# A change to a kernel

A Trainium2 kernel in Tile. Each change is traced through the code before it is run; then its result is given, and at the end why.

## The inputs

From the reference program:

~~~python
kernel_name = 'mk_adaln_d1_jaxref_r4_a8c630'
_drawn_inputs = setup_inputs
def setup_inputs(seed: int=0):
    np.random.seed(seed)
    _w = jnp.asarray
    def _L0_attn_setup():
        import jax, jax.numpy as jnp
        import numpy as np
        B, S, DIM = (2, 512, 256)
        H, DH = (16, 64)
        WIN = 128
        key = jax.random.key(seed)
        k1, k2, k3 = jax.random.split(key, 3)
        x = jax.random.normal(k1, (B, S, DIM), dtype=jnp.float32)
        Wqkv = jax.random.normal(k2, (DIM, 3 * H * DH), dtype=jnp.float32) * DIM ** (-0.5)
        Wout = jax.random.normal(k3, (H * DH, DIM), dtype=jnp.float32) * (H * DH) ** (-0.5)
        return {'x': x, 'Wqkv': Wqkv, 'Wout': Wout}
    _L0_attn_in = _L0_attn_setup()
    def _L0_ffn_setup():
        import math
        import jax, jax.numpy as jnp
        import numpy as np
        B, L, D, FF, E, K = (4, 512, 256, 1024, 8, 2)
        CAPACITY_FACTOR = 1.25
        T = B * L
        CAP = math.ceil(CAPACITY_FACTOR * T * K / E)
        key = jax.random.key(seed)
        ks = jax.random.split(key, 7)
        return {'h': jax.random.normal(ks[0], (B, L, D), dtype=jnp.float32), 'gate_w': 0.02 * jax.random.normal(ks[1], (E, D), dtype=jnp.float32), 'gate_b': jnp.zeros((E,), dtype=jnp.float32), 'W1': 0.02 * jax.random.normal(ks[2], (E, D, FF), dtype=jnp.float32), 'b1': jnp.zeros((E, FF), dtype=jnp.float32), 'W2': 0.02 * jax.random.normal(ks[3], (E, FF, D), dtype=jnp.float32), 'b2': jnp.zeros((E, D), dtype=jnp.float32)}
    _L0_ffn_in = _L0_ffn_setup()
    _L0_c = _w((lambda *s: np.random.randn(*s).astype(np.float32) * 0.05)(2, 256))
    _L0_wmod = _w((lambda *s: np.random.randn(*s).astype(np.float32) * 0.05)(256, 6 * 256) * 256 ** (-0.5))
    _d = {'L0_attn_x': _L0_attn_in['x'], 'L0_attn_Wqkv': _L0_attn_in['Wqkv'], 'L0_attn_Wout': _L0_attn_in['Wout'], 'L0_ffn_gate_w': _L0_ffn_in['gate_w'], 'L0_ffn_gate_b': _L0_ffn_in['gate_b'], 'L0_ffn_W1': _L0_ffn_in['W1'], 'L0_ffn_b1': _L0_ffn_in['b1'], 'L0_ffn_W2': _L0_ffn_in['W2'], 'L0_ffn_b2': _L0_ffn_in['b2'], 'L0_c': _L0_c, 'L0_wmod': _L0_wmod}
    _x0 = _d['L0_attn_x']
    _d['L0_attn_x'] = jax.random.normal(jax.random.fold_in(jax.random.key(seed), 1), (2, 2048, 256), dtype=_x0.dtype)
    del _x0
    return _d
def setup_inputs(seed=0):
    import zlib
    import numpy as np
    out = dict(_drawn_inputs(seed))
    spreads = {'L0_ffn_gate_b': (0.0, 0.8), 'L0_ffn_b1': (0.0, 0.8), 'L0_ffn_b2': (0.0, 0.8)}
    factors = {'L0_ffn_gate_w': 5.811, 'L0_ffn_W1': 7.522, 'L0_ffn_W2': 6.024}
    for name, (base, spread) in spreads.items():
        noise = np.random.default_rng([zlib.crc32(name.encode()), seed]).standard_normal(out[name].shape)
        drawn = base * np.exp(spread * noise) if base else spread * noise
        out[name] = jnp.asarray(drawn.astype(out[name].dtype))
    for name, factor in factors.items():
        out[name] = (out[name] * factor).astype(out[name].dtype)
    return out
~~~

## The kernel

This version passes the check below. Parts that the changes do not touch are left out, as marked.

~~~python
from contextlib import ExitStack
import concourse.bass as bass
import concourse.tile as tile
from concourse import mybir
from concourse._compat import with_exitstack
from concourse.masks import make_identity
FP = mybir.dt.float32
FR = mybir.dt.float32r
I32 = mybir.dt.int32
AF = mybir.ActivationFunctionType
ALU = mybir.AluOpType
AX = mybir.AxisListType
PSUM = bass.MemoryType.PSUM
DRAM = bass.MemoryType.DRAM
P = 128
EPS = 1e-5
MASKED = -1e30
LOG_TINY = -87.33654
BIG = 3.0e38
@with_exitstack
def adaln_block_kernel(
    ctx: ExitStack,
# ... lines 23 to 35 left out
):
    nc = tc.nc
    B, S, D = x.shape
    DH = 64
    H = wqkv.shape[1] // 3 // DH
    HD = H * DH
    E, _, FF = w1.shape
    CAP = 640
    KC = 2
    NSLOT = E * CAP
    T = B * S
    NT = T // P
    ND = D // P
    NP = H // 2
    NF = FF // P
    NB = CAP // P
    SBT = 2
    NG = NT // SBT
    GPB = S // P // SBT
    TS = SBT * P
    LOW = NB - SBT
    LATE = E * SBT * P
    QSCALE = DH ** -0.5
    ROW = D + 8
    TOK = D
    WGT = D + 2
    xf = x.rearrange("b s d -> (b s) d")
    of = out.rearrange("b s d -> (b s) d")
    dram = ctx.enter_context(tc.tile_pool(name="dram", bufs=1, space=DRAM))
    xbuf = [dram.tile([NSLOT, ROW], FP, name=f"xbuf{k}", tag=f"xbuf{k}") for k in range(KC)]
    const = ctx.enter_context(tc.tile_pool(name="const", bufs=1))
    bigw = ctx.enter_context(tc.tile_pool(name="bigw", bufs=1))
    stage = ctx.enter_context(tc.tile_pool(name="stage", bufs=2))
    ps = ctx.enter_context(tc.tile_pool(name="ps", bufs=2, space=PSUM))
    def bank(name):
        return ps.tile([P, 512], FP, tag="bank", name=name)
    ident = const.tile([P, P], FP, name="ident")
    rows = const.tile([P, B, 4, D], FP, name="rows")
    rowd = dram.tile([B, 4, D], FP, name="rowd", tag="rowd")
    b1T = const.tile([P, E * NF], FP, name="b1T")
    tri = const.tile([P, P], FP, name="tri")
    ones = const.tile([P, P], FP, name="ones")
    gwT = const.tile([P, ND, E], FP, name="gwT")
    gbias = const.tile([P, E], FP, name="gbias")
    rev = const.tile([P, E], FP, name="rev")
    pref = const.tile([P, NT + 1, KC, E], FP, name="pref")
    tokid = const.tile([P, NT], I32, name="tokid")
    eps = const.tile([P, SBT], FP, name="eps")
    mhalf = const.tile([P, SBT], FP, name="mhalf")
    xp = ctx.enter_context(tc.tile_pool(name="xp", bufs=4))
    cl = ctx.enter_context(tc.tile_pool(name="close", bufs=2))
    small = ctx.enter_context(tc.tile_pool(name="small", bufs=3))
    def split(hi, lo, raw, scale=None):
        if scale is None:
            nc.scalar.copy(hi, raw)
            nc.vector.tensor_tensor(lo, raw, hi, ALU.subtract)
        else:
            nc.scalar.mul(hi, raw, scale)
            nc.vector.scalar_tensor_tensor(lo, raw, scale, hi, ALU.mult, ALU.subtract)
    def load_split(hi, lo, src, shape, name, scale=None):
        raw = stage.tile(shape, FP, tag="raw", name=f"raw_{name}")
        nc.sync.dma_start(out=raw, in_=src)
        split(hi, lo, raw, scale)
    def load_expert(e, pool, tag):
        w = pool.tile([P, 2, ND * FF + NF * D], FR, tag=tag, name=f"we_{e}", bufs=1)
        wa = w[:, :, 0 : ND * FF].rearrange("p a (k f) -> p a k f", k=ND)
        wb = w[:, :, ND * FF :].rearrange("p a (k d) -> p a k d", k=NF)
        for i in range(2):
            s = slice(i * FF // 2, (i + 1) * FF // 2)
            load_split(
                wa[:, 0, :, s], wa[:, 1, :, s], w1[e, :, s].rearrange("(k p) f -> p k f", p=P),
                [P, ND, FF // 2], f"w1_{e}_{i}",
            )
        for i in range(2):
            s = slice(i * NF // 2, (i + 1) * NF // 2)
            load_split(
                wb[:, 0, s, :], wb[:, 1, s, :],
                w2[e, i * FF // 2 : (i + 1) * FF // 2, :].rearrange("(k p) d -> p k d", p=P),
                [P, NF // 2, D], f"w2_{e}_{i}",
            )
        return wa, wb
    attn = ExitStack()
    aw = attn.enter_context(tc.tile_pool(name="attn_w", bufs=1))
    wq = bigw.tile([P, 2, ND, 3 * HD], FR, tag="big", name="wq")
    wo = aw.tile([P, 2, NP, D], FR, name="wo")
    mask = aw.tile([P, 2, 2 * P], FP, name="mask")
    kr = aw.tile([P, 2, NP, 2 * SBT, P], FR, name="kr")
    cols = aw.tile([P, 2, ND, B], FP, name="cols")
    def load_x(g):
        xg = xp.tile([P, SBT, D], FP, tag="x", name=f"x_{g}")
        nc.sync.dma_start(
            out=xg, in_=xf[g * TS : (g + 1) * TS, :].rearrange("(t p) d -> p t d", p=P)
        )
        return xg
    xs = {}
    with tc.tile_pool(name="setup", bufs=1) as sp:
        cr = sp.tile([B * ND, P], FP, name="cr")
        nc.sync.dma_start(out=cr, in_=c.rearrange("b (k p) -> (b k) p", p=P))
        xs[0] = load_x(0)
        wm = sp.tile([P, ND, 6 * D], FP, name="wm")
        wmv = wmod.rearrange("(k p) f -> p k f", p=P)
        nc.sync.dma_start(out=wm[:, :, 0 : 2 * D], in_=wmv[:, :, 0 : 2 * D])
        gw = sp.tile([E, D], FP, name="gw")
        nc.scalar.dma_start(out=gw, in_=gate_w)
        b1r = sp.tile([E * NF, P], FP, name="b1r")
        nc.scalar.dma_start(out=b1r, in_=b1.rearrange("e (k p) -> (e k) p", p=P))
        nc.scalar.dma_start(
            out=gbias, in_=gate_b.rearrange("(a e) -> a e", a=1).to_broadcast([P, E])
        )
        make_identity(nc, ident)
        sg = sp.tile([B * ND, P], FP, name="sg")
        nc.scalar.activation(sg, cr, AF.Exp, scale=-1.0)
        nc.vector.tensor_scalar(sg, sg, 1.0, None, ALU.add)
        nc.vector.reciprocal(sg, sg)
        nc.vector.tensor_tensor(sg, sg, cr, ALU.mult)
        tp = bank("tp_c")
        nc.tensor.transpose(tp[:, 0 : B * ND], sg, ident[0 : B * ND, 0 : B * ND])
        scT = sp.tile([P, B, ND], FP, name="scT")
        nc.vector.tensor_copy(scT.rearrange("p b k -> p (b k)"), tp[:, 0 : B * ND])
        mc = bank("mod_cols")
        for m in range(2):
            for d in range(ND):
                o = (m * ND + d) * B
                for k in range(ND):
                    nc.tensor.matmul(
                        out=mc[:, o : o + B],
                        lhsT=wm[:, k, m * D + d * P : m * D + (d + 1) * P],
                        rhs=scT[:, :, k],
                        start=(k == 0),
                        stop=(k == ND - 1),
                    )
        colf = cols.rearrange("p m d b -> p (m d b)")
        nc.vector.tensor_copy(colf[:, 0 : ND * B], mc[:, 0 : ND * B])
        nc.vector.tensor_scalar(
            colf[:, ND * B : 2 * ND * B], mc[:, ND * B : 2 * ND * B], 1.0, None, ALU.add
        )
        for i in range(2):
            for j in range(3):
                f = slice(j * HD + i * HD // 2, j * HD + (i + 1) * HD // 2)
                load_split(
                    wq[:, 0, :, f], wq[:, 1, :, f], wqkv[:, f].rearrange("(k p) f -> p k f", p=P),
                    [P, ND, HD // 2], f"wq{i}_{j}", QSCALE if j == 0 else None,
                )
            if i == 0:
                nc.sync.dma_start(out=wm[:, :, 2 * D :], in_=wmv[:, :, 2 * D :])
        for i in range(2):
            s = slice(i * NP // 2, (i + 1) * NP // 2)
            load_split(
                wo[:, 0, s, :], wo[:, 1, s, :],
                wout[i * HD // 2 : (i + 1) * HD // 2, :].rearrange("(k p) d -> p k d", p=P),
                [P, NP // 2, D], f"wo{i}",
            )
        nc.gpsimd.memset(ones, 1.0)
        nc.gpsimd.affine_select(
            out=tri, in_=ones, pattern=[[1, P]], compare_op=ALU.is_gt, fill=0.0,
            base=0, channel_multiplier=-1,
        )
        zero = sp.tile([P, P], FP, name="zero")
        nc.gpsimd.memset(zero, 0.0)
        for i in range(2):
            nc.gpsimd.affine_select(
                out=mask[:, i, i * P : (i + 1) * P], in_=zero, pattern=[[1, P]],
                compare_op=ALU.is_gt, fill=MASKED, base=0, channel_multiplier=-1,
            )
            nc.gpsimd.affine_select(
                out=mask[:, i, (1 - i) * P : (2 - i) * P], in_=zero, pattern=[[-1, P]],
                compare_op=ALU.is_ge, fill=MASKED, base=0, channel_multiplier=1,
            )
        irev = sp.tile([P, E], I32, name="irev")
        nc.gpsimd.iota(irev, pattern=[[-P, E]], base=E * P, channel_multiplier=0)
        nc.vector.tensor_copy(rev, irev)
        nc.gpsimd.iota(tokid, pattern=[[P, NT]], base=0, channel_multiplier=1)
        nc.vector.memset(pref[:, 0, :, :], 0.0)
        nc.vector.memset(eps, EPS)
        nc.vector.memset(mhalf, -0.5)
        tp = bank("tp_g")
        for k in range(ND):
            nc.tensor.transpose(
                tp[:, k * E : (k + 1) * E], gw[:, k * P : (k + 1) * P], ident[0:E, 0:E]
            )
        nc.vector.tensor_copy(gwT.rearrange("p k e -> p (k e)"), tp[:, 0 : ND * E])
        tp = bank("tp_b1")
        nc.tensor.transpose(tp[:, 0 : E * NF], b1r, ident[0 : E * NF, 0 : E * NF])
        nc.vector.tensor_copy(b1T, tp[:, 0 : E * NF])
        wide4 = sp.tile([B, 4, D], FP, name="wide4")
        sgn = sp.tile([B, D], FP, name="sgn")
        mag = sp.tile([B, D], FP, name="mag")
        for g in range(2):
            mr = bank(f"mod_rows{g}")
            for k in range(ND):
                nc.tensor.matmul(
                    out=mr[0:B, :],
                    lhsT=scT[:, :, k],
                    rhs=wm[:, k, (2 + 2 * g) * D : (4 + 2 * g) * D],
                    start=(k == 0),
                    stop=(k == ND - 1),
                )
            gate, plain = (mr[0:B, 0:D], mr[0:B, D:]) if g == 0 else (mr[0:B, D:], mr[0:B, 0:D])
            nc.vector.tensor_scalar(sgn, gate, 0.0, 2.0, ALU.is_ge, ALU.mult)
            nc.vector.tensor_scalar(sgn, sgn, -1.0, None, ALU.add)
            nc.vector.tensor_tensor(mag, gate, sgn, ALU.mult)
            nc.vector.scalar_tensor_tensor(
                wide4[:, 3 * g, :], mag, 0.25, sgn, ALU.max, ALU.mult
            )
            if g == 0:
                nc.vector.tensor_copy(wide4[:, 1, :], plain)
            else:
                nc.vector.tensor_scalar(wide4[:, 2, :], plain, 1.0, None, ALU.add)
        nc.scalar.dma_start(out=rowd, in_=wide4)
        nc.scalar.dma_start(
            out=rows.rearrange("p b i d -> p (b i d)"),
            in_=rowd.rearrange("(a b) i d -> a (b i d)", a=1).to_broadcast([P, B * 4 * D]),
        )
        xs[1] = load_x(1)
        blank = stage.tile([P, ROW], FP, tag="raw", name="blank")
        nc.gpsimd.memset(blank, 0.0)
        nc.gpsimd.memset(blank[:, TOK : TOK + 1].bitcast(I32), 2 * T)
        for k in range(KC):
            nc.sync.dma_start(
                out=xbuf[k].rearrange("(p n) d -> p n d", p=P),
                in_=blank.rearrange("p (a d) -> p a d", a=1).to_broadcast(
                    [P, NSLOT // P, ROW]
                ),
            )
    wl = attn.enter_context(tc.tile_pool(name="work_late", bufs=2, reuse_waits="tile"))
    wk = attn.enter_context(tc.tile_pool(name="work", bufs=2, reuse_waits="tile"))
    psa = attn.enter_context(tc.tile_pool(name="psa", bufs=1, space=PSUM, reuse_waits="tile"))
    def norm_stats(src, name):
        mv = small.tile([P, SBT, 2], FP, tag="mv", name=f"mv_{name}")
        for t in range(SBT):
            st = small.tile([P, 6], FP, tag="st", name=f"st_{name}_{t}")
            nc.vector.bn_stats(st, src[:, t, :])
            nc.vector.bn_aggr(mv[:, t, :], st)
        ve = small.tile([P, SBT], FP, tag="ve", name=f"ve_{name}")
        nc.gpsimd.tensor_tensor(ve, mv[:, :, 1], eps, ALU.add)
        rs = small.tile([P, SBT], FP, tag="rs", name=f"rs_{name}")
        nc.gpsimd.tensor_tensor(rs, ve, mhalf, ALU.pow)
        return mv, rs
    def passes(out_, pairs, start=True, stop=True, **kw):
        last = len(pairs) - 1
        for n, ((ah, al), (bh, bl)) in enumerate(pairs):
            for i, (a, b) in enumerate(((ah, bh), (ah, bl), (al, bh))):
                nc.tensor.matmul(
                    out=out_, lhsT=a, rhs=b,
                    start=start and n == 0 and i == 0,
                    stop=stop and n == last and i == 2, **kw,
                )
    qs, vs = {}, {}
    def project(g):
        b = g // GPB
        xg = xs[g]
        mv, rs = norm_stats(xg, f"a{g}")
        yield
        z = wk.tile([P, SBT, D], FP, tag="t2", name=f"z_{g}")
        for t in range(SBT):
            nc.vector.tensor_scalar(
                z[:, t, :], xg[:, t, :], mv[:, t, 0:1], rs[:, t : t + 1],
                ALU.subtract, ALU.mult,
            )
        yield
        tp = bank(f"tp_h{g}")
# ... lines 297 to 301 left out
        hT = wk.tile([P, ND, TS], FP, tag="t2", name=f"hT_{g}")
# ... lines 303 to 307 left out
        hh = wk.tile([P, ND, TS], FR, tag="hh", name=f"hh_{g}")
        hl = wk.tile([P, ND, TS], FR, tag="hl", name=f"hl_{g}")
# ... lines 310 to 312 left out
        for p2 in range(NP // 2):
            for i in range(2):
# ... lines 315 to 324 left out
                if i == 0:
                    qh = wk.tile([P, 2, TS], FR, tag="qh", name=f"qh_{g}_{p2}", bufs=4)
                    ql = wk.tile([P, 2, TS], FR, tag="ql", name=f"ql_{g}_{p2}", bufs=4)
# ... lines 328 to 340 left out
            passes(
                pv,
                [
                    (
                        (hh[:, k, t * P : (t + 1) * P], hl[:, k, t * P : (t + 1) * P]),
                        (wq[:, 0, k, f], wq[:, 1, k, f]),
                    )
                    for k in range(ND)
                ],
            )
            v = wk.tile([P, 512], FP, tag=f"v{t}{hf}", name=f"v_{g}_{t}_{hf}", bufs=2 + t)
            nc.scalar.copy(v, pv)
            vs[g, t, hf] = v
            yield
    def key_blocks(g, t):
        own = (g % 2) * SBT + t
        before = (own - 1) % (2 * SBT)
        if before < own:
            return slice(before, own + 1), 0
        return slice(own, before + 1, before - own), 1
    pms, dens, pTs, avs = {}, {}, {}, {}
    def scores(g, hp):
        first = g % GPB == 0
        nm = f"{g}_{hp}"
        qh, ql = (a[:, hp % 2, :] for a in qs[g, hp // 2])
        sc = [psa.tile([P, SBT, 2 * P], FP, tag="sc", name=f"sc_{nm}_{h}", bufs=2) for h in range(2)]
        for t in range(SBT):
# ... lines 368 to 381 left out
        pm = wk.tile([P, 2, SBT, 2 * P], FP, tag="pm", name=f"pm_{nm}", bufs=3)
        mx = small.tile([P, 2, SBT], FP, tag="mx", name=f"mx_{nm}")
        den = small.tile([P, 2, SBT], FP, tag="den", name=f"den_{nm}", bufs=4)
# ... lines 385 to 401 left out
    def normalize(g, hp):
        pm, den = pms[g, hp], dens.pop((g, hp))
        nm = f"{g}_{hp}"
        rd = small.tile([P, 2, SBT], FP, tag="rd", name=f"rd_{nm}")
# ... lines 406 to 423 left out
    def turn(g, hp):
        pm = pms.pop((g, hp))
        first = g % GPB == 0
        nm = f"{g}_{hp}"
        _, bef = key_blocks(g, 0)
        own = 1 if first else 1 - bef
        pT = wl.tile([P, 2, 2 * TS], FP, tag="pT", name=f"pT_{nm}")
        lo = P if first else 0
        for h in range(2):
            tp = psa.tile([P, 2 * TS], FP, tag="tp", name=f"tp_{nm}_{h}", bufs=2)
# ... lines 434 to 444 left out
    def values(g, hp):
        pT = pTs.pop((g, hp))
        nm = f"{g}_{hp}"
        av = psa.tile([P, TS], FP, tag="av", name=f"av_{nm}")
        hf = hp // (NP // 2)
# ... lines 450 to 453 left out
        for n, (v, lo, hi, q0) in enumerate(parts):
# ... lines 455 to 461 left out
        ah = wl.tile([P, TS], FR, tag="ah", name=f"ah_{nm}")
        al = wl.tile([P, TS], FR, tag="al", name=f"al_{nm}")
# ... lines 464 to 467 left out
    def out_project(g, hp):
        ah, al = avs.pop((g, hp))
        if hp == 0:
            pos[g] = psa.tile([P, SBT, D], FP, tag="po", name=f"po_{g}")
        for t in range(SBT):
            s = slice(t * P, (t + 1) * P)
            passes(
                pos[g][:, t, :],
                [((ah[:, s], al[:, s]), (wo[:, 0, hp, :], wo[:, 1, hp, :]))],
                start=(hp == 0 and t == 0), stop=(hp == NP - 1), skip_group_check=True,
            )
    def close(g):
        b = g // GPB
        j0 = g * SBT
        late = g == NG - 1
        po, xg = pos.pop(g), xs.pop(g)
        def wide2(a):
            return a.rearrange("p (t d) -> p t d", t=1).to_broadcast([P, SBT, D])
        h2 = cl.tile([P, SBT, ROW], FP, tag="h2", name=f"h2_{g}")
        hd = h2[:, :, 0:D]
        nc.vector.tensor_tensor(hd, po, wide2(rows[:, b, 0, :]), ALU.mult)
        nc.vector.tensor_tensor(xg, xg, hd, ALU.add)
        nc.sync.dma_start(
            out=of[g * TS : (g + 1) * TS, :].rearrange("(t p) d -> p t d", p=P), in_=xg
        )
        mv, rs = norm_stats(xg, f"f{g}")
        yield
        for t in range(SBT):
            nc.vector.tensor_scalar(
                h2[:, t, 0:D], xg[:, t, :], mv[:, t, 0:1], rs[:, t : t + 1],
                ALU.subtract, ALU.mult,
            )
        nc.gpsimd.tensor_tensor(hd, hd, wide2(rows[:, b, 2, :]), ALU.mult)
        nc.gpsimd.tensor_tensor(hd, hd, wide2(rows[:, b, 1, :]), ALU.add)
        nc.gpsimd.memset(h2[:, :, D:ROW], 0.0)
        nc.gpsimd.tensor_copy(
            h2[:, :, TOK : TOK + 1].bitcast(I32),
            tokid[:, j0 : j0 + SBT].rearrange("p (t a) -> p t a", a=1),
        )
        yield
        tp = bank(f"tp_f{g}")
        for t in range(SBT):
            for k in range(ND):
                o = t * ND + k
                nc.tensor.transpose(tp[:, o * P : (o + 1) * P], h2[:, t, k * P : (k + 1) * P], ident)
        h2T = cl.tile([P, SBT * ND, P], FP, tag="h2T", name=f"h2T_{g}", bufs=1)
# ... lines 514 to 522 left out
        lg = small.tile([P, SBT, E], FP, tag="lg", name=f"lg_{g}")
# ... lines 524 to 527 left out
        def tile3(name):
            return small.tile([P, SBT, E], FP, tag=name, name=f"{name}_{g}", bufs=2)
        def tile2(name, n=SBT):
            return small.tile([P, n], FP, tag=name, name=f"{name}_{g}", bufs=2)
        def wide(a):
            return a.rearrange("p (t a) -> p t a", a=1).to_broadcast([P, SBT, E])
        revb = rev.rearrange("p (a e) -> p a e", a=1).to_broadcast([P, SBT, E])
# ... lines 535 to 541 left out
        oh = small.tile([P, SBT, KC, E], FP, tag="oh", name=f"oh_{g}")
        pick = small.tile([P, SBT, KC], FP, tag="pick", name=f"pick_{g}")
        for k in range(KC):
# ... lines 545 to 549 left out
            first = tile2("first")
            nc.vector.tensor_reduce(first, cand, AX.X, ALU.max)
            nc.vector.tensor_copy(pick[:, :, k], first)
            nc.vector.tensor_tensor(oh[:, :, k, :], revb, wide(first), ALU.is_equal)
            if k + 1 < KC:
                gone = tile3("gone")
                nc.vector.tensor_scalar(gone, oh[:, :, k, :], MASKED, None, ALU.mult)
                nc.vector.tensor_tensor(d, d, gone, ALU.add)
        for t in range(SBT):
            nc.vector.tensor_tensor(
                pref[:, j0 + t + 1, :, :], pref[:, j0 + t, :, :], oh[:, t, :, :], ALU.add
            )
        yield
        cnt = bank(f"cnt_{g}")
        n = SBT * KC * E
        ohf = oh.rearrange("p t k e -> p (t k e)")
        if not late:
            nc.tensor.matmul(out=cnt[:, 0:n], lhsT=tri, rhs=ohf, start=True, stop=False)
            nc.tensor.matmul(
                out=cnt[:, 0:n], lhsT=ones,
                rhs=pref[:, j0 : j0 + SBT, :, :].rearrange("p t k e -> p (t k e)"),
                start=False, stop=True,
            )
        else:
            kw = dict(skip_group_check=True)
            nc.tensor.matmul(out=cnt[:, 0:n], lhsT=tri, rhs=ohf, start=True, stop=False, **kw)
# ... lines 576 to 598 left out
        def own(lo, name):
            mine = small.tile([P, SBT * KC, E], FP, tag="mine", name=f"{name}_mine_{g}")
            nc.vector.tensor_tensor(
                mine.rearrange("p a e -> p (a e)"), cnt[:, lo : lo + n], ohf, ALU.mult
            )
            r = tile2(name, SBT * KC)
            nc.vector.tensor_reduce(r, mine, AX.X, ALU.add)
            return r
# ... lines 607 to 609 left out
        sslot = small.tile([P, SBT * KC], I32, tag="sslot", name=f"sslot_{g}")
# ... lines 611 to 647 left out
    later = []
    def advance(n):
        while later and n:
            if next(later[0], later) is later:
                later.pop(0)
            else:
                n -= 1
    NU = NG * NP
    plan = {}
    for g in range(NG):
        gen = project(g)
        if g == 0:
            for _ in range(4):
                next(gen)
            at = [0, 0, 1, 2, 3, 4, 5]
        else:
            n0 = max(NP * (g - 2) + NP - 2, 0)
            at = [n0, n0 + 1, n0 + 2, *range(n0 + 4, n0 + 12)]
        for n in at:
            plan.setdefault(n, []).append(gen)
    for u in range(NU + 4):
        g, hp = divmod(u, NP)
        if u % NP == 2 and g + 2 < NG:
            xs[g + 2] = load_x(g + 2)
        unit = scores(g, hp) if u < NU else iter(())
        next(unit, None)
        if 0 <= u - 1 < NU:
            normalize(*divmod(u - 1, NP))
        if 0 <= u - 2 < NU:
            turn(*divmod(u - 2, NP))
        next(unit, None)
        if 0 <= u - 3 < NU:
            values(*divmod(u - 3, NP))
        for gen in plan.get(u, ()):
            next(gen, None)
        if 0 <= u - 4 < NU:
            out_project(*divmod(u - 4, NP))
        advance(1)
        if u >= 4 and (u - 4) % NP == NP - 1:
            later.append(close((u - 4) // NP))
        if u == NU - NP + 5:
            experts = {0: load_expert(0, bigw, "big")}
    advance(-1)
    attn.close()
    mp = ctx.enter_context(tc.tile_pool(name="moe", bufs=2, reuse_waits="tile"))
    pm_ = ctx.enter_context(tc.tile_pool(name="pmoe", bufs=1, space=PSUM, reuse_waits="tile"))
    items = []
    for e in range(E):
        low, high, every = range(LOW), range(LOW, NB), range(NB)
# ... lines 697 to 703 left out
    NI = len(items)
    xts, xTs, hms, yps, b2s = {}, {}, {}, {}, {}
    def load_slots(q):
        e, tiles = items[q]
        xt = mp.tile([P, NB, ROW], FP, tag="xt", name=f"xt_{q}", bufs=3)
        i = 0
        while i < len(tiles):
            k, n = tiles[i]
            m = 1
            while i + m < len(tiles) and tiles[i + m] == (k, n + m) and n + m != LOW:
                m += 1
            r0 = LATE + (e * LOW + n) * P if n < LOW else (e * SBT + n - LOW) * P
            nc.sync.dma_start(
                out=xt[:, i : i + m, :],
                in_=xbuf[k][r0 : r0 + m * P, :].rearrange("(n p) d -> p n d", p=P),
            )
            i += m
        xts[q] = xt
    def turn_slots(q, n0):
        if n0 == 0:
            xTs[q] = [mp.tile([P, ND, CAP], FR, tag=f"xT{i}", name=f"xT{i}_{q}") for i in range(2)]
        m = min(2, len(items[q][1]) - n0)
        if m <= 0:
            return
        tp = bank(f"tp_x{q}_{n0}")
        tpv = tp.rearrange("p (d s) -> p d s", d=ND)
        for n in range(m):
            for d in range(ND):
                nc.tensor.transpose(
                    tpv[:, d, n * P : (n + 1) * P], xts[q][:, n0 + n, d * P : (d + 1) * P], ident
                )
        s = slice(n0 * P, (n0 + m) * P)
        split(xTs[q][0][:, :, s], xTs[q][1][:, :, s], tpv[:, :, 0 : m * P])
    def first_layer(q, f):
        e, tiles = items[q]
        wa = experts[e][0]
        xh, xl = xTs[q]
        bias = b1T[:, e * NF + f : e * NF + f + 1]
        W = len(tiles) * P
        per = CAP // W
        if f % per == 0:
            first_layer.at = [
                mp.tile([P, CAP], FR, tag=f"hm{i}", name=f"hm{i}_{q}_{f}", bufs=4) for i in range(2)
            ]
        o = (f % per) * W
        hh, hl = (a[:, o : o + W] for a in first_layer.at)
        r = mp.tile([P, CAP], FP, tag="r", name=f"r_{q}_{f}")
        nw = (W + 511) // 512
        for i in range(nw):
            s = slice(i * W // nw, (i + 1) * W // nw)
            ph = pm_.tile([P, 512], FP, tag="ph", name=f"ph_{q}_{f}_{i}", bufs=3)
            phv = ph[:, 0 : W // nw]
            passes(
                phv,
                [
                    (
                        (wa[:, 0, d, f * P : (f + 1) * P], wa[:, 1, d, f * P : (f + 1) * P]),
                        (xh[:, d, s], xl[:, d, s]),
                    )
                    for d in range(ND)
                ],
            )
            nc.scalar.activation(hh[:, s], phv, AF.Relu, bias=bias)
            nc.vector.tensor_scalar(r[:, s], phv, bias, 0.0, ALU.add, ALU.max)
        nc.gpsimd.tensor_tensor(hl, r[:, 0:W], hh, ALU.subtract)
        hms[q, f] = (hh, hl)
    def second_layer(q, f, only=None):
        e, tiles = items[q]
        wb = experts[e][1]
        hh, hl = hms[q, f]
        two = 1 if q == NI - 1 else 2
        if q not in yps:
            yps[q] = [
                pm_.tile([P, 2, D], FP, tag=f"y{i}", name=f"y{i}_{q}")
                for i in range((len(tiles) + two - 1) // two)
            ]
        for n in range(len(tiles)):
            if only is not None and n != only:
                continue
            s = slice(n * P, (n + 1) * P)
            passes(
                yps[q][n // two][:, n % two, :],
                [((hh[:, s], hl[:, s]), (wb[:, 0, f, :], wb[:, 1, f, :]))],
                start=(f == 0 and n % two == 0), stop=(f == NF - 1), skip_group_check=True,
            )
    def scale_of(q, n):
        k = items[q][1][n][0]
        gw_ = mp.tile([P, D], FP, tag="gw", name=f"gw_{q}_{n}")
        wt = xts[q][:, n, WGT + 2 * k : WGT + 2 * k + 2]
        nc.scalar.mul(gw_, rows[:, 0, 3, :], wt[:, 0:1])
        nc.vector.scalar_tensor_tensor(gw_, rows[:, 1, 3, :], wt[:, 1:2], gw_, ALU.mult, ALU.add)
        return gw_
    def results(q, n0, m, scales=None):
        e, tiles = items[q]
        two = 1 if q == NI - 1 else 2
        ys = mp.tile([P, 2, D], FP, tag="ys", name=f"ys_{q}_{n0}", bufs=4)
        nc.vector.tensor_tensor(
            ys[:, 0:m, :], yps[q][n0 // two][:, 0:m, :],
            b2s[e].rearrange("p (a d) -> p a d", a=1).to_broadcast([P, m, D]), ALU.add,
        )
        for i in range(m):
            n = n0 + i
            gw_ = scales[n] if scales else scale_of(q, n)
            nc.vector.tensor_tensor(ys[:, i, :], ys[:, i, :], gw_, ALU.mult)
            nc.gpsimd.indirect_dma_start(
                out=of,
                out_offset=bass.IndirectOffsetOnAxis(
                    ap=xts[q][:, n, TOK : TOK + 1].bitcast(I32), axis=0
                ),
                in_=ys[:, i, :],
                in_offset=None,
                bounds_check=T - 1,
                oob_is_err=False,
                compute_op=ALU.add,
            )
    LAG = 2
    load_slots(0)
    load_slots(1)
    for n0 in range(0, NB, 2):
        turn_slots(0, n0)
    for v in range(NI * NF + LAG):
        q, f = divmod(v, NF)
        if q < NI:
            e = items[q][0]
            new = q == 0 or items[q - 1][0] != e
            if new and f == 0:
                b2s[e] = mp.tile([P, D], FP, tag="b2", name=f"b2_{e}")
                nc.scalar.dma_start(out=b2s[e], in_=b2[e : e + 1, :].to_broadcast([P, D]))
            if new and f == 1 and e + 1 < E:
                experts[e + 1] = load_expert(
                    e + 1, *((bigw, "big") if e % 2 else (mp, "odd"))
                )
            first_layer(q, f)
            if f in (4, 5, 6) and q + 1 < NI:
                turn_slots(q + 1, 2 * (f - 4))
        if v >= LAG:
            q2, f2 = divmod(v - LAG, NF)
            m2 = len(items[q2][1])
            if q2 < NI - 1:
                second_layer(q2, f2)
                if f2 == NF - 1:
                    for n0 in range(0, m2, 2):
                        results(q2, n0, min(2, m2 - n0))
                    if q2 + 2 < NI:
                        load_slots(q2 + 2)
    q = NI - 1
    scales = [scale_of(q, n) for n in range(len(items[q][1]))]
    for n in range(len(items[q][1])):
        for f in range(NF):
            second_layer(q, f, n)
        results(q, n, 1, scales)
_INS = [
    "L0_attn_x", "L0_attn_Wqkv", "L0_attn_Wout", "L0_ffn_gate_w", "L0_ffn_gate_b", "L0_ffn_W1",
    "L0_ffn_b1", "L0_ffn_W2", "L0_ffn_b2", "L0_c", "L0_wmod",
]
def kernel(**inputs):
# ... lines 860 to 864 left out
    for name in _INS:
        a = _np.ascontiguousarray(inputs[name])
        arrays[f"in_{name}_dram"] = a
        args.append(
            nc.dram_tensor(f"in_{name}_dram", a.shape, mybir.dt.from_np(a.dtype), kind="ExternalInput").ap()
        )
    shape = arrays["in_L0_attn_x_dram"].shape
    args.append(nc.dram_tensor("out_0_dram", shape, FP, kind="ExternalOutput").ap())
# ... lines 873 to 877 left out
~~~

## The check

Each version is built for the chip and then run in the instruction-level simulator with its race detector on. The run must end, and the outputs must be finite and agree with the reference within bounds. A version can fail by a data race, a semaphore race, a deadlock, NaN or inf, wrong values, a read of memory that it has not written, or a refusal by the build. The simulator fills memory that was never written with NaN and refuses most reads of bytes that still belong to an earlier tile. Tile gives a tile its slot at its first write; tiles of one tag take their slots in the order in which the code first writes them, while other ready work may be reordered; a deadlock over slots is found when the kernel is built.

## Change 1, to the kernel above

~~~diff
--- before.py
+++ after.py
@@ -92,8 +92,8 @@
         else:
             nc.scalar.mul(hi, raw, scale)
             nc.vector.scalar_tensor_tensor(lo, raw, scale, hi, ALU.mult, ALU.subtract)
-    def load_split(hi, lo, src, shape, name, scale=None):
-        raw = stage.tile(shape, FP, tag="raw", name=f"raw_{name}")
+    def load_split(hi, lo, src, shape, name, scale=None, pool=stage):
+        raw = pool.tile(shape, FP, tag="raw", name=f"raw_{name}", bufs=2)
         nc.sync.dma_start(out=raw, in_=src)
         split(hi, lo, raw, scale)
     def load_expert(e, pool, tag):
@@ -127,137 +127,6 @@
             out=xg, in_=xf[g * TS : (g + 1) * TS, :].rearrange("(t p) d -> p t d", p=P)
         )
         return xg
-    xs = {}
-    with tc.tile_pool(name="setup", bufs=1) as sp:
-        cr = sp.tile([B * ND, P], FP, name="cr")
-        nc.sync.dma_start(out=cr, in_=c.rearrange("b (k p) -> (b k) p", p=P))
-        xs[0] = load_x(0)
-        wm = sp.tile([P, ND, 6 * D], FP, name="wm")
-        wmv = wmod.rearrange("(k p) f -> p k f", p=P)
-        nc.sync.dma_start(out=wm[:, :, 0 : 2 * D], in_=wmv[:, :, 0 : 2 * D])
-        gw = sp.tile([E, D], FP, name="gw")
-        nc.scalar.dma_start(out=gw, in_=gate_w)
-        b1r = sp.tile([E * NF, P], FP, name="b1r")
-        nc.scalar.dma_start(out=b1r, in_=b1.rearrange("e (k p) -> (e k) p", p=P))
-        nc.scalar.dma_start(
-            out=gbias, in_=gate_b.rearrange("(a e) -> a e", a=1).to_broadcast([P, E])
-        )
-        make_identity(nc, ident)
-        sg = sp.tile([B * ND, P], FP, name="sg")
-        nc.scalar.activation(sg, cr, AF.Exp, scale=-1.0)
-        nc.vector.tensor_scalar(sg, sg, 1.0, None, ALU.add)
-        nc.vector.reciprocal(sg, sg)
-        nc.vector.tensor_tensor(sg, sg, cr, ALU.mult)
-        tp = bank("tp_c")
-        nc.tensor.transpose(tp[:, 0 : B * ND], sg, ident[0 : B * ND, 0 : B * ND])
-        scT = sp.tile([P, B, ND], FP, name="scT")
-        nc.vector.tensor_copy(scT.rearrange("p b k -> p (b k)"), tp[:, 0 : B * ND])
-        mc = bank("mod_cols")
-        for m in range(2):
-            for d in range(ND):
-                o = (m * ND + d) * B
-                for k in range(ND):
-                    nc.tensor.matmul(
-                        out=mc[:, o : o + B],
-                        lhsT=wm[:, k, m * D + d * P : m * D + (d + 1) * P],
-                        rhs=scT[:, :, k],
-                        start=(k == 0),
-                        stop=(k == ND - 1),
-                    )
-        colf = cols.rearrange("p m d b -> p (m d b)")
-        nc.vector.tensor_copy(colf[:, 0 : ND * B], mc[:, 0 : ND * B])
-        nc.vector.tensor_scalar(
-            colf[:, ND * B : 2 * ND * B], mc[:, ND * B : 2 * ND * B], 1.0, None, ALU.add
-        )
-        for i in range(2):
-            for j in range(3):
-                f = slice(j * HD + i * HD // 2, j * HD + (i + 1) * HD // 2)
-                load_split(
-                    wq[:, 0, :, f], wq[:, 1, :, f], wqkv[:, f].rearrange("(k p) f -> p k f", p=P),
-                    [P, ND, HD // 2], f"wq{i}_{j}", QSCALE if j == 0 else None,
-                )
-            if i == 0:
-                nc.sync.dma_start(out=wm[:, :, 2 * D :], in_=wmv[:, :, 2 * D :])
-        for i in range(2):
-            s = slice(i * NP // 2, (i + 1) * NP // 2)
-            load_split(
-                wo[:, 0, s, :], wo[:, 1, s, :],
-                wout[i * HD // 2 : (i + 1) * HD // 2, :].rearrange("(k p) d -> p k d", p=P),
-                [P, NP // 2, D], f"wo{i}",
-            )
-        nc.gpsimd.memset(ones, 1.0)
-        nc.gpsimd.affine_select(
-            out=tri, in_=ones, pattern=[[1, P]], compare_op=ALU.is_gt, fill=0.0,
-            base=0, channel_multiplier=-1,
-        )
-        zero = sp.tile([P, P], FP, name="zero")
-        nc.gpsimd.memset(zero, 0.0)
-        for i in range(2):
-            nc.gpsimd.affine_select(
-                out=mask[:, i, i * P : (i + 1) * P], in_=zero, pattern=[[1, P]],
-                compare_op=ALU.is_gt, fill=MASKED, base=0, channel_multiplier=-1,
-            )
-            nc.gpsimd.affine_select(
-                out=mask[:, i, (1 - i) * P : (2 - i) * P], in_=zero, pattern=[[-1, P]],
-                compare_op=ALU.is_ge, fill=MASKED, base=0, channel_multiplier=1,
-            )
-        irev = sp.tile([P, E], I32, name="irev")
-        nc.gpsimd.iota(irev, pattern=[[-P, E]], base=E * P, channel_multiplier=0)
-        nc.vector.tensor_copy(rev, irev)
-        nc.gpsimd.iota(tokid, pattern=[[P, NT]], base=0, channel_multiplier=1)
-        nc.vector.memset(pref[:, 0, :, :], 0.0)
-        nc.vector.memset(eps, EPS)
-        nc.vector.memset(mhalf, -0.5)
-        tp = bank("tp_g")
-        for k in range(ND):
-            nc.tensor.transpose(
-                tp[:, k * E : (k + 1) * E], gw[:, k * P : (k + 1) * P], ident[0:E, 0:E]
-            )
-        nc.vector.tensor_copy(gwT.rearrange("p k e -> p (k e)"), tp[:, 0 : ND * E])
-        tp = bank("tp_b1")
-        nc.tensor.transpose(tp[:, 0 : E * NF], b1r, ident[0 : E * NF, 0 : E * NF])
-        nc.vector.tensor_copy(b1T, tp[:, 0 : E * NF])
-        wide4 = sp.tile([B, 4, D], FP, name="wide4")
-        sgn = sp.tile([B, D], FP, name="sgn")
-        mag = sp.tile([B, D], FP, name="mag")
-        for g in range(2):
-            mr = bank(f"mod_rows{g}")
-            for k in range(ND):
-                nc.tensor.matmul(
-                    out=mr[0:B, :],
-                    lhsT=scT[:, :, k],
-                    rhs=wm[:, k, (2 + 2 * g) * D : (4 + 2 * g) * D],
-                    start=(k == 0),
-                    stop=(k == ND - 1),
-                )
-            gate, plain = (mr[0:B, 0:D], mr[0:B, D:]) if g == 0 else (mr[0:B, D:], mr[0:B, 0:D])
-            nc.vector.tensor_scalar(sgn, gate, 0.0, 2.0, ALU.is_ge, ALU.mult)
-            nc.vector.tensor_scalar(sgn, sgn, -1.0, None, ALU.add)
-            nc.vector.tensor_tensor(mag, gate, sgn, ALU.mult)
-            nc.vector.scalar_tensor_tensor(
-                wide4[:, 3 * g, :], mag, 0.25, sgn, ALU.max, ALU.mult
-            )
-            if g == 0:
-                nc.vector.tensor_copy(wide4[:, 1, :], plain)
-            else:
-                nc.vector.tensor_scalar(wide4[:, 2, :], plain, 1.0, None, ALU.add)
-        nc.scalar.dma_start(out=rowd, in_=wide4)
-        nc.scalar.dma_start(
-            out=rows.rearrange("p b i d -> p (b i d)"),
-            in_=rowd.rearrange("(a b) i d -> a (b i d)", a=1).to_broadcast([P, B * 4 * D]),
-        )
-        xs[1] = load_x(1)
-        blank = stage.tile([P, ROW], FP, tag="raw", name="blank")
-        nc.gpsimd.memset(blank, 0.0)
-        nc.gpsimd.memset(blank[:, TOK : TOK + 1].bitcast(I32), 2 * T)
-        for k in range(KC):
-            nc.sync.dma_start(
-                out=xbuf[k].rearrange("(p n) d -> p n d", p=P),
-                in_=blank.rearrange("p (a d) -> p a d", a=1).to_broadcast(
-                    [P, NSLOT // P, ROW]
-                ),
-            )
-    wl = attn.enter_context(tc.tile_pool(name="work_late", bufs=2, reuse_waits="tile"))
     wk = attn.enter_context(tc.tile_pool(name="work", bufs=2, reuse_waits="tile"))
     psa = attn.enter_context(tc.tile_pool(name="psa", bufs=1, space=PSUM, reuse_waits="tile"))
     def norm_stats(src, name):
@@ -280,7 +149,7 @@
                     start=start and n == 0 and i == 0,
                     stop=stop and n == last and i == 2, **kw,
                 )
-    qs, vs = {}, {}
+    qs, vs, xs = {}, {}, {}
     def project(g):
         b = g // GPB
         xg = xs[g]
@@ -348,10 +217,145 @@
                     for k in range(ND)
                 ],
             )
-            v = wk.tile([P, 512], FP, tag=f"v{t}{hf}", name=f"v_{g}_{t}_{hf}", bufs=2 + t)
+            v = wl.tile([P, 512], FP, tag=f"v{t}{hf}", name=f"v_{g}_{t}_{hf}", bufs=2 + t)
             nc.scalar.copy(v, pv)
             vs[g, t, hf] = v
             yield
+    first = project(0)
+    with tc.tile_pool(name="setup", bufs=1) as sp:
+        cr = sp.tile([B * ND, P], FP, name="cr")
+        nc.sync.dma_start(out=cr, in_=c.rearrange("b (k p) -> (b k) p", p=P))
+        xs[0] = load_x(0)
+        wm = sp.tile([P, ND, 6 * D], FP, name="wm")
+        wmv = wmod.rearrange("(k p) f -> p k f", p=P)
+        nc.sync.dma_start(out=wm[:, :, 0 : 2 * D], in_=wmv[:, :, 0 : 2 * D])
+        gw = sp.tile([E, D], FP, name="gw")
+        nc.scalar.dma_start(out=gw, in_=gate_w)
+        b1r = sp.tile([E * NF, P], FP, name="b1r")
+        nc.scalar.dma_start(out=b1r, in_=b1.rearrange("e (k p) -> (e k) p", p=P))
+        nc.scalar.dma_start(
+            out=gbias, in_=gate_b.rearrange("(a e) -> a e", a=1).to_broadcast([P, E])
+        )
+        make_identity(nc, ident)
+        nc.gpsimd.memset(ones, 1.0)
+        nc.gpsimd.affine_select(
+            out=tri, in_=ones, pattern=[[1, P]], compare_op=ALU.is_gt, fill=0.0,
+            base=0, channel_multiplier=-1,
+        )
+        zero = sp.tile([P, P], FP, name="zero")
+        nc.gpsimd.memset(zero, 0.0)
+        for i in range(2):
+            nc.gpsimd.affine_select(
+                out=mask[:, i, i * P : (i + 1) * P], in_=zero, pattern=[[1, P]],
+                compare_op=ALU.is_gt, fill=MASKED, base=0, channel_multiplier=-1,
+            )
+            nc.gpsimd.affine_select(
+                out=mask[:, i, (1 - i) * P : (2 - i) * P], in_=zero, pattern=[[-1, P]],
+                compare_op=ALU.is_ge, fill=MASKED, base=0, channel_multiplier=1,
+            )
+        irev = sp.tile([P, E], I32, name="irev")
+        nc.gpsimd.iota(irev, pattern=[[-P, E]], base=E * P, channel_multiplier=0)
+        nc.vector.tensor_copy(rev, irev)
+        nc.gpsimd.iota(tokid, pattern=[[P, NT]], base=0, channel_multiplier=1)
+        nc.vector.memset(pref[:, 0, :, :], 0.0)
+        nc.vector.memset(eps, EPS)
+        nc.vector.memset(mhalf, -0.5)
+        next(first)
+        sg = sp.tile([B * ND, P], FP, name="sg")
+        nc.scalar.activation(sg, cr, AF.Exp, scale=-1.0)
+        nc.vector.tensor_scalar(sg, sg, 1.0, None, ALU.add)
+        nc.vector.reciprocal(sg, sg)
+        nc.vector.tensor_tensor(sg, sg, cr, ALU.mult)
+        tp = bank("tp_c")
+        nc.tensor.transpose(tp[:, 0 : B * ND], sg, ident[0 : B * ND, 0 : B * ND])
+        scT = sp.tile([P, B, ND], FP, name="scT")
+        nc.vector.tensor_copy(scT.rearrange("p b k -> p (b k)"), tp[:, 0 : B * ND])
+        mc = bank("mod_cols")
+        for m in range(2):
+            for d in range(ND):
+                o = (m * ND + d) * B
+                for k in range(ND):
+                    nc.tensor.matmul(
+                        out=mc[:, o : o + B],
+                        lhsT=wm[:, k, m * D + d * P : m * D + (d + 1) * P],
+                        rhs=scT[:, :, k],
+                        start=(k == 0),
+                        stop=(k == ND - 1),
+                    )
+        colf = cols.rearrange("p m d b -> p (m d b)")
+        nc.vector.tensor_copy(colf[:, 0 : ND * B], mc[:, 0 : ND * B])
+        nc.vector.tensor_scalar(
+            colf[:, ND * B : 2 * ND * B], mc[:, ND * B : 2 * ND * B], 1.0, None, ALU.add
+        )
+        next(first)
+        next(first)
+        for i in range(2):
+            for j in range(3):
+                f = slice(j * HD + i * HD // 2, j * HD + (i + 1) * HD // 2)
+                load_split(
+                    wq[:, 0, :, f], wq[:, 1, :, f], wqkv[:, f].rearrange("(k p) f -> p k f", p=P),
+                    [P, ND, HD // 2], f"wq{i}_{j}", QSCALE if j == 0 else None,
+                    pool=sp if (3 * i + j) % 2 else stage,
+                )
+        nc.sync.dma_start(out=wm[:, :, 2 * D :], in_=wmv[:, :, 2 * D :])
+        for i in range(2):
+            s = slice(i * NP // 2, (i + 1) * NP // 2)
+            load_split(
+                wo[:, 0, s, :], wo[:, 1, s, :],
+                wout[i * HD // 2 : (i + 1) * HD // 2, :].rearrange("(k p) d -> p k d", p=P),
+                [P, NP // 2, D], f"wo{i}", pool=stage if i else sp,
+            )
+        next(first)
+        tp = bank("tp_g")
+        for k in range(ND):
+            nc.tensor.transpose(
+                tp[:, k * E : (k + 1) * E], gw[:, k * P : (k + 1) * P], ident[0:E, 0:E]
+            )
+        nc.vector.tensor_copy(gwT.rearrange("p k e -> p (k e)"), tp[:, 0 : ND * E])
+        tp = bank("tp_b1")
+        nc.tensor.transpose(tp[:, 0 : E * NF], b1r, ident[0 : E * NF, 0 : E * NF])
+        nc.vector.tensor_copy(b1T, tp[:, 0 : E * NF])
+        wide4 = sp.tile([B, 4, D], FP, name="wide4")
+        sgn = sp.tile([B, D], FP, name="sgn")
+        mag = sp.tile([B, D], FP, name="mag")
+        for g in range(2):
+            mr = bank(f"mod_rows{g}")
+            for k in range(ND):
+                nc.tensor.matmul(
+                    out=mr[0:B, :],
+                    lhsT=scT[:, :, k],
+                    rhs=wm[:, k, (2 + 2 * g) * D : (4 + 2 * g) * D],
+                    start=(k == 0),
+                    stop=(k == ND - 1),
+                )
+            gate, plain = (mr[0:B, 0:D], mr[0:B, D:]) if g == 0 else (mr[0:B, D:], mr[0:B, 0:D])
+            nc.vector.tensor_scalar(sgn, gate, 0.0, 2.0, ALU.is_ge, ALU.mult)
+            nc.vector.tensor_scalar(sgn, sgn, -1.0, None, ALU.add)
+            nc.vector.tensor_tensor(mag, gate, sgn, ALU.mult)
+            nc.vector.scalar_tensor_tensor(
+                wide4[:, 3 * g, :], mag, 0.25, sgn, ALU.max, ALU.mult
+            )
+            if g == 0:
+                nc.vector.tensor_copy(wide4[:, 1, :], plain)
+            else:
+                nc.vector.tensor_scalar(wide4[:, 2, :], plain, 1.0, None, ALU.add)
+        nc.scalar.dma_start(out=rowd, in_=wide4)
+        nc.scalar.dma_start(
+            out=rows.rearrange("p b i d -> p (b i d)"),
+            in_=rowd.rearrange("(a b) i d -> a (b i d)", a=1).to_broadcast([P, B * 4 * D]),
+        )
+        xs[1] = load_x(1)
+        blank = stage.tile([P, ROW], FP, tag="raw", name="blank")
+        nc.gpsimd.memset(blank, 0.0)
+        nc.gpsimd.memset(blank[:, TOK : TOK + 1].bitcast(I32), 2 * T)
+        for k in range(KC):
+            nc.sync.dma_start(
+                out=xbuf[k].rearrange("(p n) d -> p n d", p=P),
+                in_=blank.rearrange("p (a d) -> p a d", a=1).to_broadcast(
+                    [P, NSLOT // P, ROW]
+                ),
+            )
+    wl = attn.enter_context(tc.tile_pool(name="work_late", bufs=2, reuse_waits="tile"))
     def key_blocks(g, t):
         own = (g % 2) * SBT + t
         before = (own - 1) % (2 * SBT)
@@ -480,6 +484,8 @@
         b = g // GPB
         j0 = g * SBT
         late = g == NG - 1
+        last = g >= NG - 2
+        adder = nc.vector if last else nc.gpsimd
         po, xg = pos.pop(g), xs.pop(g)
         def wide2(a):
             return a.rearrange("p (t d) -> p t d", t=1).to_broadcast([P, SBT, D])
@@ -497,8 +503,8 @@
                 h2[:, t, 0:D], xg[:, t, :], mv[:, t, 0:1], rs[:, t : t + 1],
                 ALU.subtract, ALU.mult,
             )
-        nc.gpsimd.tensor_tensor(hd, hd, wide2(rows[:, b, 2, :]), ALU.mult)
-        nc.gpsimd.tensor_tensor(hd, hd, wide2(rows[:, b, 1, :]), ALU.add)
+        adder.tensor_tensor(hd, hd, wide2(rows[:, b, 2, :]), ALU.mult)
+        adder.tensor_tensor(hd, hd, wide2(rows[:, b, 1, :]), ALU.add)
         nc.gpsimd.memset(h2[:, :, D:ROW], 0.0)
         nc.gpsimd.tensor_copy(
             h2[:, :, TOK : TOK + 1].bitcast(I32),
@@ -560,6 +566,8 @@
                 pref[:, j0 + t + 1, :, :], pref[:, j0 + t, :, :], oh[:, t, :, :], ALU.add
             )
         yield
+        if not last:
+            yield
         cnt = bank(f"cnt_{g}")
         n = SBT * KC * E
         ohf = oh.rearrange("p t k e -> p (t k e)")
@@ -655,15 +663,10 @@
     NU = NG * NP
     plan = {}
     for g in range(NG):
-        gen = project(g)
-        if g == 0:
-            for _ in range(4):
-                next(gen)
-            at = [0, 0, 1, 2, 3, 4, 5]
-        else:
-            n0 = max(NP * (g - 2) + NP - 2, 0)
-            at = [n0, n0 + 1, n0 + 2, *range(n0 + 4, n0 + 12)]
-        for n in at:
+        gen = project(g) if g else first
+        n0 = g * NP
+        at = [n0 - 6, n0 - 5, n0 - 3, n0 - 2] if g else []
+        for n in at + [max(n0 - 1, 0), n0, *range(n0 + 1, n0 + 6)]:
             plan.setdefault(n, []).append(gen)
     for u in range(NU + 4):
         g, hp = divmod(u, NP)
@@ -682,7 +685,7 @@
             next(gen, None)
         if 0 <= u - 4 < NU:
             out_project(*divmod(u - 4, NP))
-        advance(1)
+        advance(2 if u == NU - 4 else 1)
         if u >= 4 and (u - 4) % NP == NP - 1:
             later.append(close((u - 4) // NP))
         if u == NU - NP + 5:
@@ -823,6 +826,15 @@
         turn_slots(0, n0)
     for v in range(NI * NF + LAG):
         q, f = divmod(v, NF)
+        q2, f2 = divmod(v - LAG, NF)
+        m2 = len(items[q2][1])
+        ends = f2 == NF - 1 and q2 < NI - 1
+        if v >= LAG and ends:
+            second_layer(q2, f2)
+            for n0 in range(0, m2, 2):
+                results(q2, n0, min(2, m2 - n0))
+            if q2 + 2 < NI:
+                load_slots(q2 + 2)
         if q < NI:
             e = items[q][0]
             new = q == 0 or items[q - 1][0] != e
@@ -836,16 +848,8 @@
             first_layer(q, f)
             if f in (4, 5, 6) and q + 1 < NI:
                 turn_slots(q + 1, 2 * (f - 4))
-        if v >= LAG:
-            q2, f2 = divmod(v - LAG, NF)
-            m2 = len(items[q2][1])
-            if q2 < NI - 1:
-                second_layer(q2, f2)
-                if f2 == NF - 1:
-                    for n0 in range(0, m2, 2):
-                        results(q2, n0, min(2, m2 - n0))
-                    if q2 + 2 < NI:
-                        load_slots(q2 + 2)
+        if v >= LAG and q2 < NI - 1 and not ends:
+            second_layer(q2, f2)
     q = NI - 1
     scales = [scale_of(q, n) for n in range(len(items[q][1]))]
     for n in range(len(items[q][1])):
~~~

### Trace

1. Diff inventory.
 - `load_split` gains `pool=stage` and an explicit `bufs=2` on tag `raw`.
 - The setup block moves below `project`, and `wl` opens after it, so `wk` and `psa` open before `sp`.
 - `xs` is created beside `qs, vs`.
 - The `v` tiles move from `wk` to `wl`.
 - `first = project(0)` is advanced four times inside setup. The gpsimd constants move up. Half of the `raw` tiles come from `sp`. The second `wm` load comes after all six wq loads.
 - `close`: `last` and `adder` are new, with one more yield when not `last`.
 - `plan` gets new positions for g > 0, and `advance(2 ...)` applies at u = NU-4.
 - MoE loop: at the end of an item, `second_layer`, `results` and `load_slots` run before `first_layer`.

2. SBUF space, per partition. The stack was base + aw + (wl + wk) after setup, and base + aw + sp during setup. Now it is base + aw + wk + sp, then base + aw + wk + wl.
 - `wl` printed: pT 2·4096 = 8192; ah and al 2·2·1024 = 4096; v tiles 2048·(2+2+3+3) = 20480. Sum 32768.
 - `sp` printed: wm 12288, raw 2·4096 = 8192, wide4 4096, sgn and mag 2048, gw 1024, cr, b1r, sg and zero 4·512 = 2048, irev and scT about 64. Sum about 29760.
 `sp` is smaller than `wl`, and aw + wk + wl totals what it did before the move. Any unseen tile in `wk` counts in both versions; one in `wl` raises only the side already accepted. The peak does not grow.

3. PSUM: `ps` has 2 banks; `psa` has sc 2, tp 2, av 1 and po 1. That is 8 in all, as before. Opening `psa` earlier adds nothing.

4. Does `project(0)` touch `wl` before it exists? The v tiles are followed by a yield. The lines between q/k and v are left out. The old schedule gave 4 + 7 = 11 calls, and 3 + 1 + 1 + 4 + 4 fixed-looking positions for g > 0 also total 11. With NP//2 = 4 q/k pieces and 4 v pieces, three leading yields leave eight, so call 4 is the first q/k piece and calls from 5 on include v. Calls 5 and 6 run at u = 0, after `wl` is bound. The printed counts support this; the hidden lines are not guessed further.

5. Names and bytes read in the four early calls.
 - Call 1 reads `xs[0]` (loaded above), `eps` and `mhalf` (both memset just above `next(first)`).
 - Call 2 writes z in `wk`.
 - Call 3 transposes using `ident` and applies `cols`, written by the two vector instructions just before.
 - Call 4 needs `wq`, whose six load_splits precede it.
 `first` in the outer scope is not overwritten: the others are locals of `scores`, `turn` and `close`. `gen = project(g) if g else first` picks up the same generator.

6. Setup reads. `tri` reads `ones` after its memset. `tp_g`, `tp_b1` and the `mr` matmuls follow their loads; wm columns 2D onward are loaded before `mod_rows`. `wide4` is complete (0, 1, 2, 3) before the rowd DMA. `bank` tiles are evacuated in order: tp_c, mod_cols, the project banks, tp_g. No tile stays open across two later ones.

7. raw ring: wq0_0 stage, wq0_1 sp, wq0_2 stage, wq1_0 sp, wq1_1 stage, wq1_2 sp, wo0 sp, wo1 stage. Each has two slots, and each raw is released by its own split, which waits on nothing later. Could the wm load on the sync queue block them? It writes a disjoint part of `wm` and waits for no later work.

8. The plan for g > 0, n0 = 8g: calls 1–4 at n0-6, n0-5, n0-3, n0-2; 5 at n0-1; 6 at n0; 7 to 11 at n0+1 to n0+5. For g = 0, calls 6 to 11 fall at u = 0 to 5, the same offsets. `scores(g,hp)` and `values(g,hp)` also sit at the same offsets, so whatever group 0 had in time, each later group has too. g = 1: 2, 3, 5, 6, 7, 8, ..., 13, and `xs[1]` was loaded in setup. g = 15: 114 to 125; `xs[15]` is loaded at u = 106.

9. Is `kr` overwritten too soon? Group g writes the half of g-2, whose second block `scores(g-1, hp)` reads until u = n0-1. All writes are now later than before: the first at n0-2 for pairs 0 and 1, whose scores ran at n0-8 and n0-7. Safe.

10. v slots: v0 has 2 and v1 has 3. Group g replaces g-2 (t=0) or g-3 (t=1). `values(g-1,7)` at u = n0+2 reads g-1 and the t=1 tile of g-2. Neither is in the replaced slot. hh and hl have two slots: hh_g is written at n0-3 beside the last read of hh_{g-1}, in the other slot. qh has four: (g,p2) replaces (g-1,p2), already read.

11. wq's slot goes to expert 0 at u = NU-NP+5 = 125. project(15)'s eleventh call is also at 125, but the plan loop runs before `load_expert` in that trip. The margin is exact and the order is right.

12. `close`: x_{g+4} is loaded at u = 8g+18, while close(g) starts at 8g+13 and reads `xg` in its first two steps. The extra yield matters only if a close takes more than eight advances; three yields are printed before the new one and the remaining yields are partly left out. The final `advance(-1)` drains the rest before MoE reads xbuf. On vector, `adder` operates on fp32 SBUF operands, which is legal; its reads of `rows` and `hd` are ordinary tile accesses.

13. MoE. v = 0, 1: q2 = -1, items[-1] exists; at v = 1 `ends` is true but `v >= LAG` is false. v = 9: q = 1, f = 1, q2 = 0, f2 = 7: second_layer(0,7), results, load_slots(2), then any load_expert and first_layer(1,1). The read of the old weights now precedes the load that replaces them, so that wait points backward. turn_slots(q+1) at f = 4 reads `xts[q+1]` loaded at f = 1. b2s has 2 slots, and results(q-1) still reads e-1. yps of item q is first written at v = 8q+2, after results(q-1). Last: v = 8(NI-1)+1 closes item NI-2; at v = 8NI+1, q2 = NI-1 and both branches are skipped, leaving the tail loop.

14. Weighing: no certain fault is found. The riskiest new access is `wl` inside project(0), closed by the four `next(first)` calls falling before the first v piece. Next is wq's release at u = 125, closed by the plan loop standing above `load_expert`. The unseen yields of `project` and `close` leave some risk of a NameError or a slot deadlock. The forecast is a pass.

Verdict before the run: it passes the check (chance of passing: 81 in 100).

### Result

The version passed the check.

## Why change 1 passed

A near version read memory that it had not written, or went out of bounds:

~~~text
RuntimeError: Attempt to read data for sbuf tensor eps_82 (id: 16) accessed memory that's uninitialized
~~~

From that version to this one:

~~~diff
--- before.py
+++ after.py
@@ -227,5 +227,4 @@
         nc.sync.dma_start(out=cr, in_=c.rearrange("b (k p) -> (b k) p", p=P))
         xs[0] = load_x(0)
-        next(first)
         wm = sp.tile([P, ND, 6 * D], FP, name="wm")
         wmv = wmod.rearrange("(k p) f -> p k f", p=P)
@@ -262,4 +261,5 @@
         nc.vector.memset(eps, EPS)
         nc.vector.memset(mhalf, -0.5)
+        next(first)
         sg = sp.tile([B * ND, P], FP, name="sg")
         nc.scalar.activation(sg, cr, AF.Exp, scale=-1.0)
~~~

The place most likely to break is the first early step of `project(0)`. `next(first)` runs `norm_stats`, whose Pool instructions `nc.gpsimd.tensor_tensor(ve, mv[:, :, 1], eps, ALU.add)` and `nc.gpsimd.tensor_tensor(rs, ve, mhalf, ALU.pow)` read two constants. Before the change the whole setup block, memsets included, stood above every step of `project`. Now the generator advances inside setup.

The rule, from how Tile traces accesses in code order, is that a read gets a read-after-write dependency only on writes traced before it. Here `nc.vector.memset(eps, EPS)` and `nc.vector.memset(mhalf, -0.5)` stand just above `next(first)`, so both reads wait for their writers.

In the near version `next(first)` followed `xs[0] = load_x(0)`, ahead of both memsets. The add then had no writer to wait for. The message names `eps_82` as uninitialized, which matches that operand. `mhalf` had the same fault there, but the run stopped at `eps`, so that is not run.

The later early steps hold likewise: `cols` is written before the second and third `next(first)`, and `wq` is split before the fourth.

On a chip. No chip run of this version is shown, and a pass in the simulator leaves that open.

The trace in hindsight. The forecast was right. Step 5 decided it: `eps` and `mhalf` are "both memset just above `next(first)`".

Step 4 is false in "3 + 1 + 1 + 4 + 4 ... also total 11": those add to 13. The plan gives 4 + 2 + 5 = 11, and the old one 3 + 8 = 11. Step 12 is false in "close(g) starts at 8g+13": it is appended at u = 8g+11 after `advance`, so its first step is at 8g+12. Neither changes the verdict.

Step 14 ranks `wl` as riskiest, whereas the near run broke on `eps`. Step 4 on the order of q/k and v pieces, and steps 5, 8, 9, 10 and 12 in part, rest on left-out lines. The pass settles the doubts about `wl` and slot deadlock.

To carry over. When a generator's steps are moved up into a setup block, list every constant tile each step reads, helpers such as `norm_stats` included, and find its write above that `next` call in the code.
